# Dependency tracking of the GpSimd filler memsets that follow each source-row gather

A Trainium2 kernel in Tile, reviewed for correctness before it was run.

## The reference

~~~python
import numpy as np
import jax
import jax.numpy as jnp
def _softmax(x, axis=-1):
    return jax.nn.softmax(x, axis=axis)
def _gelu(x):
    return jax.nn.gelu(x, approximate=True)
def _silu(x):
    return jax.nn.silu(x)
def _sigmoid(x):
    return jax.nn.sigmoid(x)
def _layernorm(x, axis=-1, eps=1e-05):
    m = jnp.mean(x, axis=axis, keepdims=True)
    v = jnp.var(x, axis=axis, keepdims=True)
    return (x - m) / jnp.sqrt(v + eps)
def _scatter_add(tgt, idx, src, axis=0):
    return tgt.at[idx].add(src)
def _segment_sum(src, seg, n):
    return jax.ops.segment_sum(src, seg, n)
kernel_name = 'mk_gnn_resnorm_d1_gnn_r8_98109c'
def setup_inputs(seed: int=0):
    np.random.seed(seed)
    _w = jnp.asarray
    def _rec_inputs():
        import jax
        import jax.numpy as jnp
        _gk = jax.random.key(seed)
        x = -8.776e-05 + 1 * jax.random.normal(jax.random.fold_in(_gk, 1), (12500, 128), jnp.float32)
        src = jax.random.randint(jax.random.fold_in(_gk, 2), (400000,), 0, 12500, jnp.int32)
        dst = jnp.minimum((12500 * jax.random.uniform(jax.random.fold_in(_gk, 3), (400000,)) ** 2.0).astype(jnp.int32), 99999)
        _o = jnp.argsort(dst, stable=True)
        src = src[_o]
        dst = dst[_o]
        edge_weight = jax.random.uniform(jax.random.fold_in(_gk, 12), (400000,), jnp.float32, 0.0, 12)
        return (x, src, dst, edge_weight)
    x, src, dst, edge_weight = _rec_inputs()
    def _L0_gnn_setup():
        import jax, jax.numpy as jnp
        import numpy as np
        import math
        N_ATOMS = 5000
        HIDDEN = 128
        NUM_RBF = 50
        CUTOFF = 10.0
        N_EDGES = 80000
        key = jax.random.key(seed)
        ks = jax.random.split(key, 12)
        s = lambda fan_in: 1.0 / np.sqrt(fan_in)
        inp = {'h': jax.random.normal(ks[0], (N_ATOMS, HIDDEN), dtype=jnp.float32), 'edge_index': jax.random.randint(ks[1], (2, N_EDGES), 0, N_ATOMS, dtype=jnp.int64), 'distances': jax.random.uniform(ks[2], (N_EDGES,), dtype=jnp.float32) * 12.0, 'fw1': jax.random.uniform(ks[3], (NUM_RBF, HIDDEN), jnp.float32, -s(NUM_RBF), s(NUM_RBF)), 'fb1': jnp.zeros((HIDDEN,), jnp.float32), 'fw2': jax.random.uniform(ks[4], (HIDDEN, HIDDEN), jnp.float32, -s(HIDDEN), s(HIDDEN)), 'fb2': jnp.zeros((HIDDEN,), jnp.float32), 'pw': jax.random.uniform(ks[5], (HIDDEN, HIDDEN), jnp.float32, -s(HIDDEN), s(HIDDEN)), 'pb': jnp.zeros((HIDDEN,), jnp.float32), 'mw1': jax.random.uniform(ks[6], (HIDDEN, HIDDEN), jnp.float32, -s(HIDDEN), s(HIDDEN)), 'mb1': jnp.zeros((HIDDEN,), jnp.float32), 'mw2': jax.random.uniform(ks[7], (HIDDEN, HIDDEN), jnp.float32, -s(HIDDEN), s(HIDDEN)), 'mb2': jnp.zeros((HIDDEN,), jnp.float32)}
        return inp
    _L0_gnn_all = _L0_gnn_setup()
    _L0_gnn_in = {k: v for k, v in _L0_gnn_all.items() if k in ('fw1', 'fb1', 'fw2', 'fb2', 'pw', 'pb', 'mw1', 'mb1', 'mw2', 'mb2')}
    del _L0_gnn_all
    return {'x': x, 'src': src, 'dst': dst, 'edge_weight': edge_weight, 'L0_gnn_fw1': _L0_gnn_in['fw1'], 'L0_gnn_fb1': _L0_gnn_in['fb1'], 'L0_gnn_fw2': _L0_gnn_in['fw2'], 'L0_gnn_fb2': _L0_gnn_in['fb2'], 'L0_gnn_pw': _L0_gnn_in['pw'], 'L0_gnn_pb': _L0_gnn_in['pb'], 'L0_gnn_mw1': _L0_gnn_in['mw1'], 'L0_gnn_mb1': _L0_gnn_in['mb1'], 'L0_gnn_mw2': _L0_gnn_in['mw2'], 'L0_gnn_mb2': _L0_gnn_in['mb2']}
def reference(x, src, dst, edge_weight, L0_gnn_fw1, L0_gnn_fb1, L0_gnn_fw2, L0_gnn_fb2, L0_gnn_pw, L0_gnn_pb, L0_gnn_mw1, L0_gnn_mb1, L0_gnn_mw2, L0_gnn_mb2):
    import jax
    import jax.numpy as jnp
    def _L0_gnn_ref(h, edge_index, distances, fw1, fb1, fw2, fb2, pw, pb, mw1, mb1, mw2, mb2):
        import jax, jax.numpy as jnp
        import numpy as np
        import math
        N_ATOMS = 5000
        HIDDEN = 128
        NUM_RBF = 50
        CUTOFF = 10.0
        N_EDGES = 80000
        src, dst = (edge_index[0], edge_index[1])
        num_atoms = h.shape[0]
        width = CUTOFF / NUM_RBF * 0.5
        centers = jnp.linspace(0.0, CUTOFF, NUM_RBF)
        rbf = jnp.exp(-(distances[:, None] - centers) ** 2 / (2.0 * width * width))
        cut = 0.5 * (jnp.cos(jnp.pi * distances / CUTOFF) + 1.0) * (distances <= CUTOFF).astype(h.dtype)
        W = (jax.nn.silu(rbf @ fw1 + fb1) @ fw2 + fb2) * cut[:, None]
        messages = (h[src] @ pw + pb) * W
        agg = jax.ops.segment_sum(messages, dst, num_segments=num_atoms)
        return h + (jax.nn.silu(agg @ mw1 + mb1) @ mw2 + mb2)
    edge_index = jnp.stack([src, dst])
    x = _layernorm(x + _L0_gnn_ref(x, edge_index, edge_weight, L0_gnn_fw1, L0_gnn_fb1, L0_gnn_fw2, L0_gnn_fb2, L0_gnn_pw, L0_gnn_pb, L0_gnn_mw1, L0_gnn_mb1, L0_gnn_mw2, L0_gnn_mb2), axis=-1)
    return x
_drawn_inputs = setup_inputs
def setup_inputs(seed=0):
    import zlib
    import numpy as np
    out = dict(_drawn_inputs(seed))
    spreads = {'L0_gnn_fb1': (0.0, 0.8),
     'L0_gnn_fb2': (0.0, 0.346),
     'L0_gnn_pb': (0.0, 0.432),
     'L0_gnn_mb1': (0.0, 0.512),
     'L0_gnn_mb2': (0.0, 0.1)}
    factors = {'edge_weight': 4.688, 'L0_gnn_fw1': 8.0, 'L0_gnn_fw2': 7.36, 'L0_gnn_pw': 3.245}
    for name, (base, spread) in spreads.items():
        noise = np.random.default_rng([zlib.crc32(name.encode()), seed]).standard_normal(out[name].shape)
        drawn = base * np.exp(spread * noise) if base else spread * noise
        out[name] = jnp.asarray(drawn.astype(out[name].dtype))
    for name, factor in factors.items():
        out[name] = (out[name] * factor).astype(out[name].dtype)
    return out
~~~

## The kernel before

This version passed the check below.

Parts that the change does not touch are left out, as marked.

~~~python
import math
from contextlib import ExitStack
import concourse.bass as bass
import concourse.tile as tile
from concourse import mybir
from concourse.bass import ds
from concourse.masks import make_identity
from concourse._compat import with_exitstack
from concourse.expressions import smin
F32 = mybir.dt.float32
BF16 = mybir.dt.bfloat16
I32 = mybir.dt.int32
U8 = mybir.dt.uint8
AF = mybir.ActivationFunctionType
OP = mybir.AluOpType
AX = mybir.AxisListType
PSUM = bass.MemoryType.PSUM
DRAM = bass.MemoryType.DRAM
P = 128
CUTOFF = 10.0
NUM_RBF = 50
KR = NUM_RBF + 1
LN_EPS = 1e-5
W = 128
WIDE_0 = 128
WIDTHS = (56, 56, 80, 112, 80, 104, 128)
QT = 4
QE = QT * P
WS = 500
SB = 14
RB = 8
ROWS = (309, 256, 512, 512, 512, 512, 512)
CAPS = (84, 72, 136, 136, 136, 136, 136)
QB = (0, 13, 24, 46, 69, 91, 114, 141)
NC_ = len(QB) - 1
WIDE_C = 4
NQ = QB[-1]
NL = 139
AHEAD = 3
AHEAD_X = 7
FROM_X = 12
EARLY_X = 3
REST_AT = 1
FIRST_AT = 2
MORE_US = 1.5
GOT = 13
X_BUFS = 8
MASK_0 = 4
LATER = 63, (0, 1, 2, 3, 8, 9, 10, 11, 12)
OTHERS = 4, 5, 6, 7
OWN_4 = 66
DIRECT = 32
FIRST = 16
LISTS = 5
PACE = ((2, 17), (3, 26), (4, 36), (5, 54), (7, 95), (9, 125), (10, 144), (12, 170), (18, 250), (24, 324), (30, 373), (36, 458), (42, 544), (48, 612), (54, 691), (60, 754), (66, 826), (72, 902), (78, 982), (84, 1071), (90, 1139), (96, 1218), (102, 1306), (108, 1357), (114, 1414), (120, 1461), (126, 1518), (132, 1580), (138, 1646), (139, 1666))
VECTORS = ("TensorScalarPtr", "TensorTensor", "CopyPredicated", "TensorReduce", "TensorCopy",
           "BNStats")
SPILL = 4
OWN_0 = dict(length=0, two=1, part=2, f_src=3, f_dl=3, mark=5, f_cut=4, inside=1)
CLEARED = 3000
CLEAR_Q = 28
CLEAR_C = 2
PACK_US = 1.5
EARLY_US = 7
BY_SP = BY_ACT = SINGLY = ()
WERE = 22, 36, 45, 62, 67, 68, 86, 100, 102, 113, 124, 134, 135
A_ROW = 0.58
A_ROW_LATE = 0.42
AT_ONCE = 32
ACT_AT_ONCE = 16
HIDE = (3, 2, 4)
FROM_BANK = 3
LATE_0 = 4.0
DONE = (0.162, 4.9, 2.0, 1.3)
LAST = {264: 11264, 268: 11520, 270: 11776, 274: 12032, 276: 12288}
TAIL = {80: 4, 84: 4, 88: 2, 90: 2, 92: 2, 94: 2, 96: 2}
LOAD_AT = {80: 12, 84: 11, 88: 10, 90: 9}
NODES = 70
# ... lines 79 to 97 left out
):
    nc = tc.nc
    N, H = x.shape
    E = src.shape[0]
    R_MAX = max(ROWS)
    NT = -(-N // P)
    NP = 2 * NQ
    MW = 2 * (NQ * QE + QE)
    CLEAR = (0, 128 * P, 384 * P, MW)
# ... lines 107 to 111 left out
    keep = ctx.enter_context(tc.tile_pool(name="keep", bufs=1))
    dram = ctx.enter_context(tc.tile_pool(name="dram", bufs=1, space=DRAM))
    work = ctx.enter_context(tc.tile_pool(name="work", bufs=2))
    ps = ctx.enter_context(tc.tile_pool(name="ps", bufs=2, space=PSUM))
# ... lines 116 to 144 left out
    def load_rows(c):
        raw[c] = []
        of = (("r_src", src, I32), ("r_d", edge_weight, I32), ("r_dst", dst, I32))
        for name, ap, dt in of if c == 0 else of[1:] + of[:1]:
            t = work.tile([P, R_MAX], dt, name=name, bufs=2)[:, :ROWS[c]]
# ... lines 150 to 155 left out
    ident = keep.tile([P, P], F32, name="ident")
    make_identity(nc, ident)
    quad_sb = [keep.tile([P, QT, H], F32, name=f"quad{k}") for k in range(GOT)]
    x4_sb = [keep.tile([P, QT, H], F32, name=f"x4{k}") for k in range(X_BUFS)]
    quad_sb += x4_sb
    iota_i = quad_sb[0].rearrange("p j f -> p (j f)").bitcast(I32)[:, :WS]
    nc.gpsimd.iota(iota_i, pattern=[[1, WS]], base=0, channel_multiplier=0)
    part_i = keep.tile([P, 1], I32, name="part_i")
    nc.gpsimd.iota(part_i, pattern=[[0, 1]], base=0, channel_multiplier=1)
    zero_i = keep.tile([P, 376], I32, name="zero_i")
    packed = dram.tile([LISTS, MW], I32, name="packed")
# ... lines 167 to 173 left out
    aggT = keep.tile([P, N], F32, name="aggT")
# ... lines 175 to 182 left out
    def load(name, shape, ap, eng=nc.sync):
        t = keep.tile(shape, F32, name=name)
# ... lines 185 to 193 left out
    w1_sb = keep.tile([P, 2, H], F32, name="w1_sb")
    fb2_f, mb1_f, mb2_f = (keep.tile([96, H], F32, name=k) for k in ("fb2_f", "mb1_f", "mb2_f"))
    fw2_sb, mw1_sb, mw2_sb = (keep.tile([H, H], F32, name=k)
# ... lines 197 to 202 left out
    eps = keep.tile([P, 1], F32, name="eps")
    part_f = keep.tile([P, 1], F32, name="part_f")
    nc.vector.memset(eps, LN_EPS)
    half_pi = keep.tile([P, 1], F32, name="half_pi")
    nc.vector.memset(half_pi, math.pi / 2)
    warm = keep.tile([P, 1], F32, name="warm")
    nc.scalar.copy(warm, half_pi)
    ones = keep.tile([P, P], F32, name="ones")
    nc.vector.memset(ones, 1.0)
    ones_b = keep.tile([96, QE], BF16, name="ones_b")
    nc.vector.memset(ones_b, 1.0)
    bias_b = {}
    for name in ("pb", "fb2", "mb1", "mb2"):
        bias_b[name] = keep.tile([96, 4, H], BF16, name=name + "_b")
    for name in ("pb", "fb2", "mb1", "mb2"):
        nc.vector.memset(bias_b[name], 0.0)
    took = keep.tile([P, NC_ + 1], F32, name="took")
    nc.vector.memset(took, 0.0)
    low = keep.tile([P, NC_ + 1], F32, name="low")
    nc.vector.memset(low, 0.0)
    nc.vector.tensor_copy(part_f, part_i)
    iota_n = keep.tile([P, WS], F32, name="iota_n")
# ... lines 225 to 229 left out
    even = keep.tile([64, 64], F32, name="even")
    before = keep.tile([P, P], F32, name="before")
    nc.vector.tensor_scalar(before, iota_n[:, :P], part_f, None, op0=OP.is_gt)
    FIRST_W = 2 * DIRECT * P
    turns, end = (keep.tile([P, 1], F32, name=k) for k in ("turns", "end"))
    side_of = {}
    def sides(n, v=nc.gpsimd):
        side = side_of[n] = keep.tile([P, 1], F32, name=f"side{n}")
# ... lines 238 to 246 left out
    k_f, rbf_scale, rbf_bias = (keep.tile([P, 1], F32, name=k)
# ... lines 248 to 255 left out
    def part_of(name, t, k, less=True):
        p = work.tile([96, H], BF16, name=f"part{k}", bufs=1)
# ... lines 258 to 270 left out
    srci = keep.tile([P, NP, 2], I32, name="srci")
    cut = keep.tile([P, NP, 2], F32, name="cut")
    dl = keep.tile([P, NP, 2], F32, name="dl")
    base_i = keep.tile([1, NP], I32, name="base_i")
    cnt = keep.tile([P, NC_], F32, name="cnt")
    span = keep.tile([P, NC_], F32, name="span")
    run = keep.tile([P, 1], F32, name="run")
    bad_i = keep.tile([1, 3], I32, name="bad_i")
    late_f = keep.tile([P, NC_], F32, name="late_f")
    nc.vector.memset(late_f, 0.0)
    lim = keep.tile([64, NC_], F32, name="lim")
    def shift_of(c):
        return DONE[1 if c < 2 else 2 if c < WIDE_C else 3]
    def limits(v):
# ... lines 285 to 287 left out
        root = keep.tile([64, NC_], F32, name="root")
# ... lines 289 to 297 left out
    proj = nc.dram_tensor("proj", [N, H], F32).ap()
    near_d = nc.dram_tensor("near_d", [NP, 2 * P], F32).ap()
    free = [ps.tile([P, 512], F32, name=f"bank{k}", bufs=1) for k in range(4)]
# ... lines 301 to 316 left out
    LB = RB + SB
# ... lines 318 to 368 left out
    def columns(c, nodes, r_d, first, D, CAP, at_i):
        n = CAP - D
        front = nodes[:, D:CAP]
        def rowed(dt, name):
            return work.tile([P, max(CAPS)], dt, name=name, bufs=1)[:, :CAP]
# ... lines 374 to 390 left out
        line = work.tile([P, max(CAPS), 2], I32, name="line", bufs=2)[:, :n]
# ... lines 392 to 401 left out
        pool[0] = max(pool[0], clock[0]) + 1.35
        nc.gpsimd.indirect_dma_start(
            out=packed.rearrange("s (w o) -> (s w) o", o=1),
            out_offset=bass.IndirectOffsetOnAxis(ap=at_i[:, 0:1], axis=0),
            in_=line.rearrange("p e w -> p (e w)"), in_offset=None)
        return there
    def place_at(at, side):
        at_f = work.tile([P, 1], F32, name="at_f")
        nc.vector.tensor_scalar(at_f, at[:, 0:1], 2.0, end, op0=OP.mult, op1=OP.min)
        at_i = work.tile([P, 1], I32, name="at_i")
# ... lines 412 to 424 left out
    def pack_first():
        c, R, CAP, D = 0, ROWS[0], CAPS[0], DIRECT
        bits = (R - 1).bit_length()
        def rowed(dt, name, bufs=1):
            return work.tile([P, R_MAX], dt, name=name, bufs=bufs)[:, :R]
        def few(dt, name):
            return work.tile([P, D], dt, name=name, bufs=1)
        r_d, r_dst, r_src = raw[c]
        key = work.tile([P, R_MAX], F32, name="key", tag="step", bufs=1)[:, :R]
# ... lines 434 to 437 left out
        for k in range(0, FIRST, 8):
            most_f = work.tile([P, 8], F32, name="most_f")
# ... lines 440 to 463 left out
        first = work.tile([P, 1], F32, name="first")
# ... lines 465 to 471 left out
        def listing():
            t = ps.tile([P, 2, 2 * W], F32, name="sums", bufs=2)
# ... lines 474 to 506 left out
        rest = work.tile([P, 1], F32, name="rest", bufs=1)
# ... lines 508 to 540 left out
        turned_d = work.tile([D, P], F32, name="turned_d", bufs=1)
# ... lines 542 to 557 left out
    def direct_rest(length, dl_d, few, p_d):
        D = DIRECT
# ... lines 560 to 575 left out
    def pack(c):
        R, CAP = ROWS[c], CAPS[c]
        bits = (R - 1).bit_length()
        def rowed(dt, name, n=R, bufs=1):
            return work.tile([P, max(n, R_MAX) if n == R else max(CAPS)], dt, name=name,
                             bufs=bufs)[:, :n]
        r_d, r_dst, r_src = raw[c]
        first = work.tile([P, 1], F32, name="first")
# ... lines 584 to 642 left out
        for b in range(bits):
# ... lines 644 to 656 left out
            if early:
                go = ps.tile([P, 2, 2 * W], F32, name="sums", bufs=2)
# ... lines 659 to 677 left out
                free.append(mask)
            yield one(n)
        yield from columns(c, nodes, r_d, first, 0, CAP, at_i)
        awake[c] = pool[0] + (2.2 if c == 1 else 3.0)
        awake[0] = clock[0] + LATE_0
        yield 0
        yield from unpack(c)
    def unpack(c):
        while c > 1 and todo[0] < c:
            awake[c] = max(clock[0] + 0.5, awake[todo[0]] if awake[todo[0]] < math.inf else 0.0)
            yield 0
        p0, p1 = 2 * QB[c] + (DIRECT // 2 if c == 0 else 0), 2 * QB[c + 1]
        np_ = p1 - p0
        pair = work.tile([64, 3, 512], I32, name="pair", bufs=1)
        def listed(t, a, b, l0, l1):
            (nc.scalar if c < 1 else nc.sync).dma_start(t[a:b, :l1 - l0],
                              packed[l0:l1, (p0 + a) * 512:(p0 + b) * 512]
                              .rearrange("s (p w) -> p s w", w=512))
        for a, b in parts(np_):
            listed(pair, a, b, 0, 3)
        if c < 2:
            more_ = np_ if c == 0 else SPILL
            also = work.tile([P, 2, QE], F32, name="s", bufs=3).bitcast(I32)
            listed(also, 0, more_, 3, LISTS)
        awake[c] = max(awake[c], clock[0]) + (6 if c < 1 else 3.5 if c < 2 else 4.0)
        yield 0
        def alike_in(k):
            nc.vector.tensor_tensor(pair[:more_, :LISTS - 3, k::2], pair[:more_, :LISTS - 3, k::2],
                                    also[:more_, :LISTS - 3, k::2], OP.bitwise_or)
        def one_of(to, k):
            nc.vector.tensor_tensor(to, pair[:np_, 0, k::2], pair[:np_, 1, k::2], OP.bitwise_or)
            nc.vector.tensor_tensor(to, to, pair[:np_, 2, k::2], OP.bitwise_or)
        if c < 2:
            alike_in(0)
            yield 0.6
        def paired(dt, name):
            if c == 0:
                k = OWN_0[name]
                if k > 3:
                    return aggT[:np_, N - (k - 3) * 256:N - (k - 4) * 256].bitcast(dt)
                v = quad_sb[GOT - 1] if k < 2 else own(1, "msg", 0)
                v = v.rearrange("p j f -> p (j f)").bitcast(dt)
                return v[:np_, k % 2 * 256:k % 2 * 256 + 256]
            return work.tile([64, 256], dt, name=name, bufs=1)[:np_]
        two = paired(I32, "two")
        one_of(two, 0)
        part = paired(I32, "part")
        nc.vector.tensor_scalar(part, two, SB, (1 << SB) - 1, op0=OP.logical_shift_right,
                                op1=OP.bitwise_and)
        f_src = paired(F32, "f_src")
        if c == NC_ - 1:
            spread = paired(F32, "f_cut")
            nc.vector.scalar_tensor_tensor(spread, two, float(1 << 2 * SB), iota_n[:np_, :256],
                                           op0=OP.is_lt, op1=OP.mult)
            nc.vector.tensor_add(f_src, part, spread)
            nc.vector.tensor_scalar(f_src, f_src, float(N - 1), None, op0=OP.min)
        else:
            nc.vector.tensor_scalar(f_src, part, float(N - 1), None, op0=OP.min)
        yield 1.4
        def turned():
            t = bank()
            held.append(c)
            return t, t.rearrange("p (j e) -> p j e", j=2)
        def back(t):
            held.remove(c)
            free.append(t)
        def later(more=0.0):
            if c or known[0] >= DIRECT // QT:
                awake[c] = clock[0] + (5.0 if known[0] >= QB[c + 1] else 1.0 if c == 0 else 2.5) + more
                return 0.0
            return 0.5
        length = paired(I32, "length")
        def lengths():
            if c < 2:
                alike_in(1)
            one_of(length, 1)
            for a, b in parts(np_):
                nc.sync.dma_start(near_d[p0 + a:p0 + b], length[a:b].bitcast(F32))
            stored.add(c)
        def to_places(f, to):
            t, tp = turned()
            for j in range(2):
                nc.tensor.transpose(tp[:, j, :np_], f[:, j * P:(j + 1) * P], ident[:np_, :np_])
            if to is srci:
                lengths()
                yield 1.4 if c < 2 else 0.8
            if to is dl:
                nc.tensor.matmul(tp[0:1, 0, P:P + np_], base, ident[:np_, :np_], start=True, stop=True)
            yield later(-2.0 if c == 1 and to is srci else 0.0)
            nc.vector.tensor_copy(to[:, p0:p0 + np_, :].rearrange("p r j -> p j r"),
                                  tp[:, :, :np_])
            if to is dl:
                nc.vector.tensor_copy(base_i[:, p0:p0 + np_], tp[0:1, 0, P:P + np_])
            back(t)
        yield from to_places(f_src, srci)
        clock[0] += 1.2
        fetches(clock[0], most[0])
        if fetched[0] >= QT * min(most[0], known[0]):
            pool[0] = max(pool[0], clock[0] + 0.4)
        known[0] = QB[c + 1]
        yield 0
        mine = [q for q in SINGLY if QB[c] <= q < QB[c + 1]]
        if mine:
            at_row = work.tile([64, P], I32, name="at_row", bufs=3)
            nc.vector.tensor_scalar(at_row[:np_], f_src[:, :P], float(4 * H), None, op0=OP.mult)
            for q in mine:
                p = 2 * (q - QB[c])
                singles[q in BY_ACT].extend((q, e, at_row[p:p + 1]) for e in range(P))
        part = paired(I32, "part")
        nc.vector.tensor_scalar(part, two, (1 << SB) - 1, None, op0=OP.bitwise_and)
        base = work.tile([64, 1], F32, name="base", bufs=4)[:np_]
        nc.vector.tensor_scalar(base, part[:, 0:1], float((CLEARED if c <= CLEAR_C else N) - WIDTHS[c]),
                                None, op0=OP.min)
        yield 0.6
        if c < WIDE_C:
            t, tp = turned()
            nc.tensor.matmul(tp[:np_, 0, 0:1], even[:np_, :np_], base, start=True, stop=True)
            yield later()
            base = work.tile([64, 1], F32, name="base", bufs=4)[:np_]
            nc.vector.tensor_copy(base, tp[:np_, 0, 0:1])
            back(t)
            yield 0.7
        f_dl = paired(F32, "f_dl")
        nc.vector.tensor_scalar(f_dl, part, base, None, op0=OP.subtract)
        yield from to_places(f_dl, dl)
        yield 2.4
        mark = paired(F32, "mark")
        nc.vector.tensor_scalar(mark, two, float(1 << 2 * SB), -1.0, op0=OP.is_ge, op1=OP.mult)
        if c:
            nc.vector.scalar_tensor_tensor(late_f[:np_, c:c + 1], base, lim[:np_, c:c + 1],
                                           mark[:, 0:1], op0=OP.is_lt, op1=OP.mult)
        nc.vector.tensor_reduce(low[:np_, c:c + 1], length.bitcast(F32), AX.X, OP.min)
        f_cut = paired(F32, "f_cut")
        nc.vector.tensor_scalar(f_cut, length.bitcast(F32), -2 * CUTOFF, 2 * CUTOFF,
                                op0=OP.max, op1=OP.min)
        nc.scalar.activation(f_cut, f_cut, AF.Sin, scale=math.pi / (2 * CUTOFF))
        nc.scalar.activation(f_cut, f_cut, AF.Square)
        yield 1.0
        inside = paired(F32, "inside")
        nc.vector.scalar_tensor_tensor(inside, f_dl, 0.0, mark, op0=OP.is_ge, op1=OP.mult)
        yield 0.42
        nc.vector.scalar_tensor_tensor(inside, f_dl, float(WIDTHS[c]), inside, op0=OP.is_lt, op1=OP.mult,
                                       accum_out=took[:np_, c:c + 1])
        yield 0.42
        yield later(4.0)
        nc.vector.scalar_tensor_tensor(f_cut, f_cut, -1.0, mark, op0=OP.add, op1=OP.mult)
        yield from to_places(f_cut, cut)
        yield 1.3
    xT_of = {}
    def turn(t0, x4=None):
        r = [P] * 4 if x4 is not None else rows(t0, 4)
        n = sum(r)
        xp = bank()
        if x4 is None:
            x4 = x_sb.pop(t0)
        for k, m in enumerate(r):
            nc.tensor.transpose(xp[:, k * P:k * P + m], x4[:m, k, :], ident[:m, :m])
        xT = work.tile([P, 4 * P], F32, name="xT", bufs=3)
        nc.scalar.copy(xT[:, :n], xp[:, :n])
        free.append(xp)
        xT_of[t0] = xT
    def project(t0):
        r = rows(t0, 4)
        b = bank()
        h = b.rearrange("p (k f) -> p k f", k=4)
        rows_times(h, xT_of.pop(t0), pw_sb, bias_b["pb"], r)
        hp = work.tile([P, 4, H], F32, name="hp", bufs=3)
        for a, c, m in alike(r):
            nc.scalar.copy(hp[:m, a:a + c], h[:m, a:a + c])
        free.append(b)
        node_dma(t0, hp, proj, True, 4)
    def multiply(q):
        b = bank()
        h = b.rearrange("p (k f) -> p k f", k=4)
        rows_times(h, xT_of.pop(("got", q)), pw_sb, bias_b["pb"], [P] * 4)
        nc.scalar.copy(got_of[q], h)
        free.append(b)
    d_of, rbf_of, ph_of, t_of, s_of, pu_of, got_of, pa_of, hot_of = ({} for _ in range(9))
    row_sb = nc.alloc_sbuf_tensor("row_sb", [P, 4, H], F32).ap()
    idle_sb = nc.alloc_sbuf_tensor("idle_sb", [P, H], F32).ap()
    def own(q, name, also):
        k = q % (4 if q >= OWN_4 else 2)
        if k > 1:
            return quad_sb[OTHERS[2 * also + k - 2]]
        if (name, k) not in own_sb:
            own_sb[name, k] = keep.tile([P, QT, H], F32, name=f"{name}{k}")
        return own_sb[name, k]
    own_sb = {}
    singles, alone, regs, row_at = ([], []), {}, {}, [0.0]
    ROW_SEMS = 3
    row_sem = [[tc.alloc_semaphore(f"rows{k}_{i}") for i in range(ROW_SEMS)] for k in range(2)]
    d_sb = nc.alloc_sbuf_tensor("d_sb", [P, 3, QE], F32).ap()
    d_sem = [tc.alloc_semaphore(f"lengths{i}") for i in range(3)]
    last_own = {}
    def on_own(dma, sem, group):
        dma.then_inc(sem, 16)
        tc.no_tile_sem_insts.add(dma.ins.name)
        own = group, str(dma.ins.engine)
        if any(group == g for g, _ in last_own):
            tc.declare_no_dep(dma.ins, group=group, keep=last_own.get(own, []),
                              reason="who read the buffer waited on sem")
        last_own[own] = [dma.ins]
        tc.add_to_no_dep_group(group, dma.ins)
    def one_row(act):
        eng, of, n = (nc.scalar, BY_ACT, ACT_AT_ONCE) if act else (nc.sync, BY_SP, AT_ONCE)
        q, e, i = singles[act].pop(0)
        k = of.index(q)
        if e == 0:
            alone[q] = row_sb[:, 3 + k % 2, :] if act else row_sb[:, k % 3, :]
        if e % n == 0:
            _, regs[act] = nc.values_load_multi_w_load_instructions(
                i[:, e:e + n], engines=[eng.engine], min_val=0,
                max_val=(N - 1) * 4 * H, skip_runtime_bounds_check_because=
                "sources are at most N - 1 where they are copied")
        row = eng.dma_start(alone[q][e:e + 1, :].bitcast(U8),
                            proj.rearrange("n f -> (n f)").bitcast(U8)[ds(regs[act][e % n], 4 * H)]
                            .rearrange("(o f) -> o f", o=1))
        on_own(row, row_sem[act][k % ROW_SEMS], "rows")
    def one_by_one():
        row_at[0] = max(row_at[0], clock[0] - 8.0)
        while singles[0] and row_at[0] < clock[0]:
            row_at[0] += A_ROW if todo else A_ROW_LATE
            one_row(0)
    def beside(n):
        while n and singles[1]:
            n -= 1
            one_row(1)
    def fetch(q, idx=None, table=None, js=range(QT)):
        got = quad_sb[place_of(q) if q >= 0 else 0]
        for j in js:
            if q in SINGLY and j == 0:
                continue
            i = srci[:, 2 * q + j // 2, j % 2:j % 2 + 1] if idx is None else idx[:, j:j + 1]
            g = nc.gpsimd.indirect_dma_start(
                out=got[:, j, :], out_offset=None, in_=proj if table is None else table,
                in_offset=bass.IndirectOffsetOnAxis(ap=i, axis=0))
            if PACE[0][0] <= q < NL:
                tc.add_manual_dep(
                    g.ins, vectors[min(pace(q, j), len(vectors)) - 1],
                    mybir.DependencyInfo(mybir.DependencyClass.Sync, mybir.DependencyReason.DATA))
            if q >= 0:
                nc.gpsimd.memset(idle_sb, 0.0)
        got_of[q] = got
    def quads(o):
        return [q for q in (2 * o, 2 * o + 1) if q < NL]
    def radial(o, lengths):
        n = math.prod(lengths.shape) // QE
        v = lengths.rearrange("(o h) e -> o h e", o=1)
        if o < 0:
            d = quad_sb[1].rearrange("p j f -> p (j f)")
            nc.gpsimd.dma_start(d, v.to_broadcast([64, 2, QE]))
        else:
            d = d_sb[:, o % 3, :]
            eng = nc.sync if o < 3 else nc.scalar
            on_own(eng.dma_start(d, v.to_broadcast([64, 2, QE])), d_sem[o % 3], "lengths")
        d_of[o] = d, n
    next_o, based = [0], [0]
    def radials(to):
        while next_o[0] < min(to, based[0] + 3, -(-NL // 2)):
            o = next_o[0]
            if not all(chunk_of(q) in stored for q in quads(o)):
                break
            a, b = 4 * o, 2 * quads(o)[-1] + 2
            radial(o, near_d[a:b].rearrange("(h t) e -> h (t e)", t=2))
            next_o[0] += 1
    def chunk_of(q):
        return max(c for c in range(NC_) if QB[c] <= q)
    def basis(o):
        if o not in d_of:
            for q in quads(o):
                while chunk_of(q) not in stored:
                    go_on(todo[0])
            radials(o + 1)
        d, n = d_of.pop(o)
        u = 2 * KR
        rbf = work.tile([P, QE], F32, name="rbf")
        if o >= 0:
            nc.scalar.wait_ge(d_sem[o % 3], 16 * (o // 3 + 1))
        a = nc.scalar.activation(rbf[:u], d[:u], AF.Square, bias=rbf_bias[:u], scale=rbf_scale[:u])
        if o >= 0:
            tc.declare_no_dep(a.ins, group="lengths", reason="waits on d_sem")
        beside(HIDE[0])
        nc.scalar.activation(rbf[:u], rbf[:u], AF.Exp, scale=-1.0 / (2.0 * width * width))
        beside(HIDE[1])
        rbf_of[o] = rbf, n
        if o >= 0:
            based[0] = o + 1
            radials(o + 4)
    def first(o):
        rbf, n = rbf_of.pop(o)
        ph = ps.tile([P, 2, QE], F32, name="ph", bufs=1)
        for h in range(n):
            nc.tensor.matmul(ph[:, h, :], w1_sb[:2 * KR, h, :], rbf[:2 * KR], start=True, stop=True)
        ph_of[o] = ph, n
    def silu(o):
        ph, n = ph_of.pop(o)
        s = work.tile([P, 2, QE], F32, name="s", bufs=3)
        nc.scalar.activation(s[:, :n], ph[:, :n], AF.Silu)
        beside(HIDE[2])
        for h in range(n):
            s_of[2 * o + h] = s[:, h]
    def second(q):
        s = s_of.pop(q)
        pu = bank()
        nc.tensor.matmul(pu, ones_b[:, :P], bias_b["fb2"].rearrange("k j f -> k (j f)"), start=True,
                         stop=False)
        for j in range(QT):
            nc.tensor.matmul(pu[:, j * H:(j + 1) * H], s[:, j * P:(j + 1) * P], fw2_sb,
                             start=False, stop=(j == QT - 1))
        pu_of[q] = pu
    def message(q, js=(0, QT)):
        gathers(q + 1)
        msg = own(q, "msg", 0)
        a, b = js
        if q in SINGLY and a == 0:
            act = q in BY_ACT
            k = (BY_ACT if act else BY_SP).index(q)
            assert q in alone and all(s[0] != q for s in singles[act])
            nc.vector.wait_ge(row_sem[act][k % ROW_SEMS], 16 * P * (k // ROW_SEMS + 1))
            m = nc.vector.tensor_mul(msg[:, 0, :], pu_of[q][:, :H], alone.pop(q))
            tc.declare_no_dep(m.ins, group="rows", reason="waits on row_sem")
            a = 1
        nc.vector.tensor_mul(msg[:, a:b, :], pu_of[q].rearrange("p (j f) -> p j f", j=QT)[:, a:b, :],
                             got_of[q][:, a:b, :])
        if b == QT:
            free.append(pu_of.pop(q))
            got_of.pop(q)
        gathers()
        return msg
    def place(q):
        hot = own(q, "hot", 1)
        for j in range(QT):
            at = 2 * q + j // 2, slice(j % 2, j % 2 + 1)
            nc.vector.tensor_scalar(hot[:, j, :wide(q)], iota_n[:, :wide(q)], dl[:, at[0], at[1]],
                                    cut[:, at[0], at[1]], op0=OP.is_equal, op1=OP.mult)
            gathers()
        hot_of[q] = hot
    def wide(q):
        return WIDE_0 if q < DIRECT // QT else WIDTHS[chunk_of(q)]
    def windows(q):
        return 1 if chunk_of(q) < WIDE_C else 2
    def sum_up(q, msg, js=range(QT)):
        hot = hot_of[q]
        if q % 2 == 0 and 0 in js:
            pa_of["two"] = ps.tile([P, 2, 2 * W], F32, name="sums", bufs=2)
        pa = pa_of[q] = pa_of["two"][:, q % 2, :]
        n = QT // windows(q)
        for j in js:
            k = j // n
            nc.tensor.matmul(pa[:, k * W:k * W + wide(q)], msg[:, j, :], hot[:, j, :wide(q)],
                             start=(j % n == 0), stop=(j % n == n - 1))
    bases = {}
    def bases_of(quads_now):
        a, n = quads_now[0], 2 * len(quads_now)
        step = 2 // windows(a)
        _, v = nc.values_load_multi_w_load_instructions(
            base_i[0:1, 2 * a:2 * a + n].rearrange("o (w t) -> o w t", t=step)[:, :, 0],
            engines=[mybir.EngineType.DVE], min_val=0, max_val=N - wide(quads_now[-1]),
            skip_runtime_bounds_check_because="bases are destinations, and end in the table")
        for i, (q, k) in enumerate((q, k) for q in quads_now for k in range(windows(q))):
            bases[q, k] = v[i]
    def base_of(q, ks=(0, 1)):
        for k in ks:
            if k == windows(q):
                break
            _, v = nc.values_load_multi_w_load_instructions(
                base_i[0:1, 2 * q + k:2 * q + k + 1], engines=[mybir.EngineType.DVE],
                min_val=0, max_val=N - wide(q),
                skip_runtime_bounds_check_because="bases are destinations, and end in the table")
            bases[q, k] = v[0]
    def added(q):
        return max((q - 2) // 2 * 2 if q < NL - 14 else q - 1 if q < NL - 8 else q, 0)
    def add(q, ks=(0, 1)):
        pa = pa_of[q]
        for k in ks[:windows(q)]:
            to = aggT[:, ds(bases.pop((q, k)), wide(q))]
            nc.vector.tensor_add(to, to, pa[:, k * W:k * W + wide(q)])
            gathers()
        done[0] = q + (ks[-1] == 1)
    zs_of, py_of, done = {}, {}, [0]
    def node_first(t0, sums=None):
        n = sum(rows(t0))
        if sums is None:
            assert done[0] == NL or t0 * P + n <= done_to(2 * done[0])
            sums = aggT[:, t0 * P:t0 * P + n]
        pz = bank()
        nc.tensor.matmul(pz[:, :n], bias_b["mb1"][:, 0, :], ones_b[:, :n], start=True, stop=False)
        nc.tensor.matmul(pz[:, :n], mw1_sb, sums, start=False, stop=True)
        s = work.tile([P, QE], F32, name="zs", tag="hp", bufs=3)
        nc.scalar.activation(in_turn(s[:, :n], n), by_tile(pz[:, :n], n), AF.Silu)
        free.append(pz)
        zs_of[t0] = s
    def node_second(t0):
        py_of[t0] = bank()
        rows_times(py_of[t0].rearrange("p (k f) -> p k f", k=4), zs_of.pop(t0),
                   mw2_sb, bias_b["mb2"], rows(t0))
    def node_x(t0):
        py_of[t0] = bank()
        py, y = py_of[t0].rearrange("p (k f) -> p k f", k=4), x_sb[t0]
        n = len(rows(t0))
        nc.tensor.matmul(py[:, :n, :], ones_b[:, :P], bias_b["mb2"][:, :n, :], start=True, stop=False)
        for k, m in enumerate(rows(t0)):
            for _ in range(2):
                nc.tensor.matmul(py[:m, k, :], ident[:m, :m], y[:m, k, :], start=False, stop=False)
    def node_rest(t0, st):
        py = py_of[t0].rearrange("p (k f) -> p k f", k=4)
        z = zs_of.pop(t0)
        for k, m in reversed(list(enumerate(rows(t0)))):
            nc.tensor.matmul(py[:m, k, :], z[:, k * P:k * P + m], mw2_sb, start=False, stop=(k == 0))
        for k, m in enumerate(rows(t0)):
            nc.vector.bn_stats(st[:m, k, :], py[:m, k, :])
    def node_stats(t0, st):
        r = rows(t0)
        y, b = x_sb[t0], py_of.pop(t0)
        py = b.rearrange("p (k f) -> p k f", k=4)
        for a, c, m in alike(r):
            nc.vector.scalar_tensor_tensor(y[:m, a:a + c], y[:m, a:a + c], 2.0, py[:m, a:a + c],
                                           op0=OP.mult, op1=OP.add)
        free.append(b)
        for k, m in enumerate(r):
            nc.vector.bn_stats(st[:m, k, :], y[:m, k, :])
    def variances(group, st):
        n = sum(len(rows(t)) for t in group)
        both = work.tile([P, 20, 2], F32, name="both_m", bufs=2)[:, :n]
        dif, v = (work.tile([P, 20], F32, name=k, bufs=2)[:, :n] for k in ("dif", "v"))
# ... lines 1103 to 1105 left out
        nc.vector.tensor_add(v, both[:, :, 1], dif)
        return group, both, v
    def roots(group, both, v):
        s = work.tile([P, 20], F32, name="dev", bufs=2)[:, :v.shape[1]]
        nc.scalar.activation(s, v, AF.Sqrt, bias=eps, scale=1.0 / H)
        return group, both, s
    def deviations(group, st):
        return roots(*variances(group, st))
    def scales(group, both, s):
        n = s.shape[1]
        r, by = (work.tile([P, 20], F32, name=k, bufs=2)[:, :n] for k in ("rs", "by"))
        nc.vector.reciprocal(r, s)
        nc.vector.scalar_tensor_tensor(by, both[:, :, 0], -0.5, r, op0=OP.mult, op1=OP.mult)
        at = 0
        for t in group:
            ready.append((t, r[:, at:], by[:, at:]))
            at += len(rows(t))
# ... lines 1123 to 1136 left out
    def statistics():
        st = work.tile([P, 20, 6], F32, name="st")
        nc.vector.memset(st, 0.0)
        return st
    def finish(t0, at):
        n = sum(rows(t0))
        y = x_sb[t0] = x4_sb[0]
        node_dma(t0, y, x, False, eng=nc.gpsimd, at=at)
        sums = quad_sb[OTHERS[0]].rearrange("p j f -> p (j f)")[:, :n]
        nc.vector.tensor_copy(sums, aggT[:, ds(at, n)])
# ... lines 1147 to 1152 left out
        for k in range(len(rows(t0))):
            scaled(t0, y, rs, by, k, False)
        node_dma(t0, x_sb.pop(t0), out, True, eng=nc.gpsimd, at=at)
    def finish_all():
        with tc.For_i(0, N // (4 * P), 1) as block:
# ... lines 1158 to 1201 left out
    def keep_busy(n):
        ph = ps.tile([P, 2, QE], F32, name="ph", bufs=1)
# ... lines 1204 to 1206 left out
    def count():
        miss = keep.tile([P, 5], F32, name="miss")
# ... lines 1209 to 1492 left out
    mean, r = (work.tile([P, 20], F32, name=k, bufs=2)[:, :2] for k in ("by", "rs"))
# ... lines 1494 to 1507 left out
    def more(q):
# ... lines 1509 to 1517 left out
        pa_of["two"] = ps.tile([P, 2, 2 * W], F32, name="sums", bufs=2)
# ... lines 1519 to 1521 left out
    def everything():
        nc.vector.memset(aggT, 0.0)
        steps, seen = -(-E // QE), -E % QE // P
        left = work.tile([P, 1], F32, name="left", bufs=1)
        nc.vector.memset(left, float(steps - 1))
        def again(e0):
            def column(ap, dt, name):
                t = work.tile([P, QT], dt, name=name, bufs=1)
                nc.gpsimd.dma_start(t, ap[ds(e0, QE)].rearrange("(j p) -> p j", p=P))
                return t
            idx = column(src, I32, "idx")
            loc_i = column(dst, I32, "loc_i")
            lengths = column(edge_weight, F32, "lengths")
            loc = work.tile([P, QT], F32, name="loc", bufs=1)
            nc.vector.tensor_copy(loc, loc_i)
            wgt = work.tile([P, QT], F32, name="wgt", bufs=1)
            near = work.tile([P, QT], F32, name="near", bufs=1)
            nc.vector.tensor_scalar(near, lengths, CUTOFF, 0.5, op0=OP.is_le, op1=OP.mult)
            if seen:
                last = work.tile([P, 1], F32, name="last", bufs=1)
# ... lines 1542 to 1544 left out
            fold(wgt, lengths, work.tile([P, QT], F32, name="fold_f", bufs=1),
                 work.tile([P, QT], I32, name="fold_i", bufs=1))
# ... lines 1547 to 1584 left out
_INS = ["x", "src", "dst", "edge_weight", "L0_gnn_fw1", "L0_gnn_fb1", "L0_gnn_fw2", "L0_gnn_fb2",
        "L0_gnn_pw", "L0_gnn_pb", "L0_gnn_mw1", "L0_gnn_mb1", "L0_gnn_mw2", "L0_gnn_mb2"]
def kernel(**inputs):
# ... lines 1588 to 1594 left out
    for name in _INS:
        a = _np.ascontiguousarray(inputs[name])
        arrays[f"in_{name}_dram"] = a
        args.append(nc.dram_tensor(f"in_{name}_dram", a.shape, _mybir.dt.from_np(a.dtype), kind="ExternalInput").ap())
    shape = tuple(_np.shape(inputs["x"]))
    args.append(nc.dram_tensor("out_0_dram", shape, _mybir.dt.float32, kind="ExternalOutput").ap())
# ... lines 1601 to 1605 left out
~~~

## The change

In `fetch`, after every indirect gather with `q >= 0`, GpSimd runs a filler memset into `idle_sb`, a scratch tensor that nothing reads. All these memsets write the same bytes, so Tile tracks a write-after-write dependency from each to the one before. The change wraps the memset in `idle()`, which declares it free of dependencies on the other members of a group named "idle" and then adds it to that group. The gather queue should then carry no ordering between fillers, while the data path stays as it was.

~~~diff
--- before.py
+++ after.py
@@ -854,8 +854,12 @@
         free.append(b)
     d_of, rbf_of, ph_of, t_of, s_of, pu_of, got_of, pa_of, hot_of = ({} for _ in range(9))
     row_sb = nc.alloc_sbuf_tensor("row_sb", [P, 4, H], F32).ap()
     idle_sb = nc.alloc_sbuf_tensor("idle_sb", [P, H], F32).ap()
+    def idle():
+        i = nc.gpsimd.memset(idle_sb, 0.0).ins
+        tc.declare_no_dep(i, group="idle", reason="nobody reads it")
+        tc.add_to_no_dep_group("idle", i)
     def own(q, name, also):
         k = q % (4 if q >= OWN_4 else 2)
         if k > 1:
             return quad_sb[OTHERS[2 * also + k - 2]]
@@ -915,9 +919,9 @@
                 tc.add_manual_dep(
                     g.ins, vectors[min(pace(q, j), len(vectors)) - 1],
                     mybir.DependencyInfo(mybir.DependencyClass.Sync, mybir.DependencyReason.DATA))
             if q >= 0:
-                nc.gpsimd.memset(idle_sb, 0.0)
+                idle()
         got_of[q] = got
     def quads(o):
         return [q for q in (2 * o, 2 * o + 1) if q < NL]
     def radial(o, lengths):
~~~

## The check

The check is the build for the chip, then a run in the instruction-level simulator with its race detector on. The run must end, and the outputs must be finite and agree with the reference within bounds. The ways it can end:

A. it passes
B. a data race: two accesses to the same memory (SBUF, PSUM or DRAM) that nothing orders, a PSUM bank conflict among them
C. a semaphore race: a wait that different increments can meet, or an increment or clear that is not ordered with a wait and can change what the wait sees
D. deadlock or hang: instructions wait on each other for ever, whether the build finds the cycle, the simulator stops, or the run times out
E. NaN or inf turns up in an output or on the way
F. wrong values: finite, but they differ from the reference by more than the check allows
G. a read of memory that was never written or still holds another tile's data, or an access out of bounds
H. the build refuses the kernel: no space, an operand or instruction that the hardware rules do not allow, or a check of the builder such as low-precision accumulation
I. the chip stops the program with an error

## The review, before the run

The arithmetic does not change. `idle_sb` is allocated once with `nc.alloc_sbuf_tensor("idle_sb", [P, H], F32)`, and the code shown has no reader and no writer of it except this memset. The risk lies in the declaration itself and in what the race detector makes of unordered writes.

**1. The first call and the empty group (least trusted place).**
- `idle()` calls `tc.declare_no_dep(i, group="idle", ...)` before any `tc.add_to_no_dep_group("idle", i)`. At the first gather with `q >= 0` the group therefore has zero members and its name has never been registered.
- The existing helper `on_own` makes the same pair of calls in the same order. It guards the first: `if any(group == g for g, _ in last_own):`.
- That guard does not ask whether this engine has an earlier DMA, since `last_own.get(own, [])` already covers that case with an empty `keep`. It asks whether the group has any member at all. It serves little purpose unless declaring against an unknown group is refused.
- The other two declarations agree. `declare_no_dep(a.ins, group="lengths")` in `basis` is reached only after `radial` has added a DMA for that `o`. `declare_no_dep(m.ins, group="rows")` comes only after `one_row`.
- So no declaration in the passing version shown ever met an empty group; `idle()` is the first that does. If the builder checks the name, tracing stops at the first filler, before any simulation.
- Nothing shown proves that it raises, but no line closes the suspicion.

**2. Unordered writes to `idle_sb`.**
- From the second call on, the write-after-write edge between fillers is dropped, and no other semaphore orders them. The gathers between them wait on vector instructions, from `q = 2` on also through `add_manual_dep`, not on a memset.
- On the machine this is benign. The Trainium skill's "GPSIMD Engine Reference" says each Q7 core serves its own 16 partitions of every instruction and starts the next after finishing its share. Every filler covers the same 128 partitions, so each core rewrites only its own bytes with the same zeros. The documented hazard is reading partitions that a different core wrote.
- A detector that counts only semaphore edges could still report two Pool writes to one address. This is the second risk.

**3. Reordering.**
- `tc.manual_schedule()` makes every engine issue its instructions in the order written, so even without these edges a filler is not scheduled ahead of the gather before it. A filler reads nothing and holds no tile slot, so dropping the edges cannot close a cycle or starve a pool.
- The gathers keep their own edges on `srci`, `proj` and the `quad_sb` buffers, because they never join the "idle" group.

**4. Semaphore counts.**
- `d_sem` and `row_sem` are untouched. The waits `16 * (o // 3 + 1)` still match one increment of 16 per DMA on each of the three slots.
- `idle()` does not add the memset to `no_tile_sem_insts`, so Tile's own tick accounting on GpSimd remains. The group name "idle" does not collide with "lengths" or "rows".

**5. API shape.**
- `.ins` on a returned instruction is already used for `activation`, `tensor_mul` and `indirect_dma_start`, so taking it from `memset` should work.
- `keep` is optional, as the call in `basis` shows.
- `idle` is defined before `fetch` in the same scope.

**6. Memory, numerics, loops.**
- No new SBUF or PSUM is allocated, and shapes and dtypes are unchanged.
- The `q >= 0` guard still excludes fetches made with a negative `q`.
- No uninitialised read is introduced, since the scratch is never read.
- `vectors` is indexed against vector instructions, so a GpSimd change does not shift it.

The decisive question is whether an empty group is accepted. The guard in `on_own` is the only evidence in the code, and it points to refusal.

Chances: A 33%, B 18%, C 1%, D 2%, E 0%, F 1%, G 1%, H 43%, I 1%.

Forecast: H.

## The result

The version failed with a data race.

~~~text
RaceCondition: Single-core race (core 0)
WRITE(idle_sb) without proper synchronization with prior op WRITE(idle_sb) which is Pool instruction #17, but this WRITE is only synchronized with Pool instructions through #14.
Prior Instruction I-255 :  PL Memset out=[dt.float32@idle_sb_set:[[128, 128], [1, 128]]] mode=Const constant=0 
Current Instruction I-259 :  PL Memset out=[dt.float32@idle_sb_set:[[128, 128], [1, 128]]] mode=Const constant=0 
~~~

## The repair

A later version passed the same check. Against the failing version:

~~~diff
--- before.py
+++ after.py
@@ -847,24 +847,33 @@
         free.append(b)
         node_dma(t0, hp, proj, True, 4)
     def multiply(q):
         b = bank()
         h = b.rearrange("p (k f) -> p k f", k=4)
         rows_times(h, xT_of.pop(("got", q)), pw_sb, bias_b["pb"], [P] * 4)
         nc.scalar.copy(got_of[q], h)
         free.append(b)
     d_of, rbf_of, ph_of, t_of, s_of, pu_of, got_of, pa_of, hot_of = ({} for _ in range(9))
-    row_sb = nc.alloc_sbuf_tensor("row_sb", [P, 4, H], F32).ap()
-    idle_sb = nc.alloc_sbuf_tensor("idle_sb", [P, H], F32).ap()
+    idle_sb = nc.alloc_sbuf_tensor("idle_sb", [P, 5, H], F32).ap()
+    idles = [0, None]
     def idle():
-        i = nc.gpsimd.memset(idle_sb, 0.0).ins
-        tc.declare_no_dep(i, group="idle", reason="nobody reads it")
+        k = idles[0] % 5
+        idles[0] += 1
+        i = nc.gpsimd.memset(idle_sb[:, k, :], 0.0).ins
+        tc.declare_no_dep(i, group="idle", keep=[idles[1]] if k == 0 and idles[1] else [],
+                          reason="the fifth in front was waited for")
+        if k == 4:
+            idles[1] = i
         tc.add_to_no_dep_group("idle", i)
+        if k == 0 and idles[0] > 1:
+            tc.add_manual_dep(
+                i, idles[1].name,
+                mybir.DependencyInfo(mybir.DependencyClass.Sync, mybir.DependencyReason.DATA))
     def own(q, name, also):
         k = q % (4 if q >= OWN_4 else 2)
         if k > 1:
             return quad_sb[OTHERS[2 * also + k - 2]]
         if (name, k) not in own_sb:
             own_sb[name, k] = keep.tile([P, QT, H], F32, name=f"{name}{k}")
         return own_sb[name, k]
     own_sb = {}
     singles, alone, regs, row_at = ([], []), {}, {}, [0.0]
@@ -881,19 +890,19 @@
             tc.declare_no_dep(dma.ins, group=group, keep=last_own.get(own, []),
                               reason="who read the buffer waited on sem")
         last_own[own] = [dma.ins]
         tc.add_to_no_dep_group(group, dma.ins)
     def one_row(act):
         eng, of, n = (nc.scalar, BY_ACT, ACT_AT_ONCE) if act else (nc.sync, BY_SP, AT_ONCE)
         q, e, i = singles[act].pop(0)
         k = of.index(q)
         if e == 0:
-            alone[q] = row_sb[:, 3 + k % 2, :] if act else row_sb[:, k % 3, :]
+            alone[q] = idle_sb[:, 3 + k % 2, :] if act else idle_sb[:, k % 3, :]
         if e % n == 0:
             _, regs[act] = nc.values_load_multi_w_load_instructions(
                 i[:, e:e + n], engines=[eng.engine], min_val=0,
                 max_val=(N - 1) * 4 * H, skip_runtime_bounds_check_because=
                 "sources are at most N - 1 where they are copied")
         row = eng.dma_start(alone[q][e:e + 1, :].bitcast(U8),
                             proj.rearrange("n f -> (n f)").bitcast(U8)[ds(regs[act][e % n], 4 * H)]
                             .rearrange("(o f) -> o f", o=1))
         on_own(row, row_sem[act][k % ROW_SEMS], "rows")
~~~

## Which parts matter

Each of these was run through the same check:

- only the part of the repair at lines 890 to 890 (from `alone[q] = row_sb[:, 3 + k % 2, :] if act else row_sb[:, k % 3, :]`) of the failing version: failed with a data race, as before

## Why

`idle_sb` is one buffer of `[P, H]`, and every filler writes all of it. Before the change, `fetch` ran `nc.gpsimd.memset(idle_sb, 0.0)` with Tile's ordinary tracking. Each filler overwrote the bytes of the one before it, and that version passed.

The change adds two calls around the memset: `tc.declare_no_dep(i, group="idle", reason="nobody reads it")` and `tc.add_to_no_dep_group("idle", i)`. From the second filler on, the write-after-write edge to the earlier fillers is gone, and nothing replaces it. There is no `keep`, no semaphore and no manual dependency between fillers. The stated reason answers a read after a write. The conflict is between two writes.

The tool message fits this. The earlier write of `idle_sb` is Pool instruction #17. The later one, also a Pool `Memset` of the same 128 by 128 pattern, is synchronized only with Pool instructions through #14. Some other wait covers up to #14, and none reaches #17. The detector does not accept same-engine program order as ordering here. Which gathers these two fillers follow, and which wait supplied #14, is not settled. The first filler met an empty group and the build still went on, because the message concerns two traced fillers.

The repair turns the buffer into five slots: `idle_sb` becomes `[P, 5, H]`, and `k = idles[0] % 5` picks `idle_sb[:, k, :]`. Count the fillers from 0.

- Fillers 0 to 4 write five different slots, so they need no order among themselves.
- Filler 4 is stored by `idles[1] = i`.
- Filler 5 has `k == 0`, and `idles[0]` is already 6. It therefore gets `tc.add_manual_dep` on filler 4 with class `Sync`, and `keep=[idles[1]]`.
- If Pool runs the fillers in code order, that wait covers fillers 0 to 4. Fillers 5 to 9 then rewrite slots 0 to 4 behind it.
- Filler 10 waits for filler 9, and so on.

In that order, two writes of one slot have a wait between them, at the cost of one declared dependency per five fillers instead of one tracked edge per filler. This cures the race: it adds real ordering and does not merely hide the report. The slots alone could bring the conflict back at filler 5, and the wait alone on one slot would leave fillers 1 to 4 without a wait of their own (both not run). Whether `keep` is needed beside the manual dependency is not shown. That the scheduler left the fillers in code order follows from `tc.manual_schedule()`, under which Pool issues its instructions in the order written.

The other part of the repair removes `row_sb` and lets `one_row` take its rows from `idle_sb`. Its one changed line inside `one_row` was run alone and failed with a data race as before, so it does not cure anything. It pays for the larger buffer: `[P, 4, H]` plus `[P, H]` becomes `[P, 5, H]`, which is 2560 bytes per partition either way. In the code shown `one_row` never runs, because `BY_SP = BY_ACT = SINGLY = ()` leaves `mine` empty and `singles` unfilled. If `SINGLY` were ever filled, the fillers would write zeros over the fetched rows (not run).

## On a chip

Most likely only the checker objects: both writes put the same 0.0 in the same bytes, and no line shown reads `idle_sb`, so the order of landing cannot change any result. This rests on the code, and on the Trainium skill's "GPSIMD Engine Reference", where each Q7 core keeps its own 16 partitions and the documented hazard is reading what another core wrote. No chip run is shown.

## The review in hindsight

The review named the true cause as its second risk and gave it 18%, behind H and a pass: "A detector that counts only semaphore edges could still report two Pool writes to one address." It chose H instead.

The step that went wrong is the inference about the guard in `on_own`: "It serves little purpose unless declaring against an unknown group is refused." That was assumed from a helper's shape. The message, which concerns two traced fillers, shows that an empty group was accepted.

The code held better evidence. Every other declaration shown names the wait that stands in for the dropped edge: "who read the buffer waited on sem", "waits on d_sem", "waits on row_sem". `idle()` says only "nobody reads it", and the review itself noted that "no other semaphore orders them". With the race detector part of the check, that sentence should have decided for B. The point that the overlap is "benign" on the machine was sound, but it answers a different question from the one the check asks.

## What to carry to other kernels

When a change removes a tracked dependency, look for the wait that replaces it, and ask separately about write after write: a buffer that nobody reads can still have conflicting writers. The race detector did not take program order on Pool as ordering between two memsets of the same bytes. Where a buffer rotates over several slots, check that a wait on the earlier use falls between two uses of the same slot: count the slots against the spacing of the waits, and check that the instructions run in the order the count assumes.
